# DLRM forward pass: embedding bags, pairwise dot products and MLPs

A Trainium2 kernel in raw Bass, and a series of changes to it. Each change is traced through the code, then its result is given.

A first phase gathers embedding rows table by table with GPSIMD, forms running sums on the vector and tensor engines, stores them to `sums`, and runs the bottom MLP alongside. A second phase walks 16 groups of 256 samples: GPSIMD fetches bag sums into `bags`, the tensor engine transposes them into `p_t`, forms dot products in `p_z`, transposes the pairs through `p_t` again and runs the top MLP through `p_m` and `p_acc`. The list `order` interleaves the MLP steps "M" and "P" of one group with the steps "T", "Z" and "R" of later groups, and the tensor, scalar and vector engines all walk the same list. The buffers `p_t`, `p_z` and `p_m` have two banks each, and the scalar and vector engines empty them. Counting semaphores such as `s_t`, `s_tfree`, `s_m` and `s_mfree`, whose awaited values are computed from group and step numbers, order the writes and reads between engines.

## The inputs

The reference program's inputs, by name, type and shape:

~~~text
r_lS_o: int32 [26, 4096]
r_lS_i: int32 [26, 4096]
L0_rec_dense_x: float32 [4096, 13]
L0_rec_emb_w: float32 [26, 6250, 128]
L0_rec_bot_w0: float32 [512, 13]
L0_rec_bot_b0: float32 [512]
L0_rec_bot_w1: float32 [256, 512]
L0_rec_bot_b1: float32 [256]
L0_rec_bot_w2: float32 [128, 256]
L0_rec_bot_b2: float32 [128]
L0_rec_top_w0: float32 [1024, 479]
L0_rec_top_b0: float32 [1024]
L0_rec_top_w1: float32 [1024, 1024]
L0_rec_top_b1: float32 [1024]
L0_rec_top_w2: float32 [512, 1024]
L0_rec_top_b2: float32 [512]
L0_rec_top_w3: float32 [256, 512]
L0_rec_top_b3: float32 [256]
L0_rec_top_w4: float32 [1, 256]
L0_rec_top_b4: float32 [1]
~~~

## The kernel

This version passes the check below. Parts that the changes do not touch are left out, as marked.

~~~python
import concourse.bass as bass
from concourse import mybir
from contextlib import ExitStack
import numpy as np
P = 128
TABLES = 26
BATCH = 4096
ROWS = 6250
D = 128
J = BATCH // P
TILES = BATCH // P
NF = TABLES + 1
SHIFTS = NF // 2
PAIRS = NF * SHIFTS
NONE = 1 << 20
TREE = BATCH.bit_length() - 1
DENSE = 13
BOT = [512, 256, 128]
TOP = [1024, 1024, 512, 256]
HALF = 12, 14
MB = 256
STEPS = BATCH // MB
ND = 15
NB = 256
GROUPS = BATCH // NB
CHUNK = 1024
CHUNKS = STEPS
PAIR_CHUNK = 13
SHORT = PAIRS - 2 * P
JQ = 8
QUARTERS = 4
class Chain:
    def __init__(self, engine, sem):
        self.engine, self.sem, self.base, self.n = engine, sem, 0, 0
    def round(self, r, per_round, before):
        self.base, self.n = r * per_round + before, 0
    def did(self, ins):
        self.n += 1
        ins.then_inc(self.sem, 1)
    def settle(self):
        self.engine.wait_ge(self.sem, self.base + self.n)
    def step(self, ins):
        self.did(ins)
        self.settle()
def view(t, offset, dims, partitions=P, start=0):
    whole = t[:]
    width = whole.ap[0][0]
    return bass.AP(whole.tensor, whole.offset + start * width + offset,
                   [[width, partitions]] + [list(d) for d in dims])
def rec_kernel(nc, offsets, indices, dense_t, emb, bw0, bw1, bw2, bbias, tw0x, tws, tw4, tbias, tb4, out):
# ... lines 51 to 54 left out
    ALU = mybir.AluOpType
    ACT = mybir.ActivationFunctionType
    AX = mybir.AxisListType
    sums = nc.dram_tensor("sums", [TABLES * BATCH, D], f32).ap()
    last_row = nc.dram_tensor("last_row", [TILES, P, TABLES], i32).ap()
    dense_out = nc.dram_tensor("dense_out", [P, BATCH], f32).ap()
    dense_part = nc.dram_tensor("dense_part", [STEPS, P, 8, MB], f32).ap()
    sums_v = sums.rearrange("(t p j) d -> t p (j d)", p=P, j=J)
    ctx = ExitStack()
    with ctx:
        def sb(name, shape, dt, c=ctx):
            return c.enter_context(nc.sbuf_tensor(name, shape, dt))
        def pb(name, shape, dt, c=ctx):
            return c.enter_context(nc.psum_tensor(name, shape, dt))
        def sem(name):
            return ctx.enter_context(nc.semaphore(name))
# ... lines 71 to 87 left out
        with ExitStack() as one:
# ... lines 89 to 140 left out
            def _(sp):
                idx_v = indices.rearrange("t (p j) -> p t j", j=J)
                for n, tables in enumerate((slice(0, 2), slice(2, TABLES))):
                    sp.dma_start(idx_raw[:, tables, :], idx_v[:, tables, :]).then_inc(s_idx[n], 16)
                sp.dma_start(off_i[:], offsets).then_inc(s_off, 16)
                sp.dma_start(bw0_sb[:], bw0).then_inc(s_bw, 16)
                sp.dma_start(bw1_sb[:], bw1.rearrange("(k p) o -> p k o", p=P)).then_inc(s_bw, 16)
                sp.dma_start(bw2_sb[:], bw2.rearrange("(k p) o -> p k o", p=P)).then_inc(s_bw, 16)
                sp.dma_start(bbias_sb[:], bbias).then_inc(s_bw, 16)
                sp.dma_start(bias_sb[:], tbias).then_inc(s_w0, 16)
                sp.dma_start(w4_sb[:], tw4).then_inc(s_w0, 16)
                sp.dma_start(b4_sb[:], tb4).then_inc(s_w0, 16)
                sp.dma_start(w0x_sb[:], tw0x).then_inc(s_w0, 16)
                sp.wait_ge(s_last, 1)
                sp.dma_start(last_row.rearrange("i p t -> p i t"), last_i[:]).then_inc(s_lasto, 16)
                sp.wait_ge(s_starts_i, 2)
                sp.wait_ge(s_lasto, 16)
                def stores(r, u):
                    for c in range(QUARTERS):
                        sp.wait_ge(s_summed[u], r * QUARTERS + c + 1)
                        sp.dma_start(sums_v[bass.ds(r * 2 + u, 1), :, bass.ts(c, JQ * D)].rearrange("a p n -> p (a n)"),
                                     rows[u][:, bass.ts(c, JQ), :].rearrange("p j d -> p (j d)")).then_inc(s_stored[u][c], 16)
                def pair(r, mlp):
                    for u in range(2):
                        if mlp:
                            step = r * 2 + u
                            if not isinstance(step, int) or step > 0:
                                sp.wait_ge(s_wlo, step)
                            sp.dma_start(w_raw[:], tws[bass.ds(step * P, P), :]).then_inc(s_wraw, 16)
                            if not isinstance(step, int) or step > 0:
                                sp.wait_ge(s_mm, step * ND)
                            sp.dma_start(xd[:], dense_t[:, bass.ds(step * MB, MB)]).then_inc(s_xd, 16)
                        stores(r, u)
                pair(0, True)
                with sp.Fori(1, STEPS // 2) as r:
                    pair(r, True)
                with sp.Fori(STEPS // 2, TABLES // 2) as r:
                    pair(r, False)
                sp.wait_ge(s_xo, 16 * STEPS)
                for u in range(2):
                    sp.wait_ge(s_part[u], 16 * 4 * STEPS)
                sp.wait_ge(s_w0, 64)
                for u in range(2):
                    for c in range(QUARTERS):
                        sp.wait_ge(s_stored[u][c], 16 * (TABLES // 2))
            @block.gpsimd
            def _(pool):
                pool.iota(table_base[:], pattern=[[ROWS, TABLES], [0, J]], base=0, channel_multiplier=0,
                          allow_small_or_imprecise_dtypes=True).then_inc(s_pool, 1)
                pool.iota(last_base[:], pattern=[[BATCH, TABLES]], base=-1, channel_multiplier=0,
                          allow_small_or_imprecise_dtypes=True).then_inc(s_pool, 1)
                pool.iota(column[:], pattern=[[1, P]], base=0, channel_multiplier=0,
                          allow_small_or_imprecise_dtypes=True).then_inc(s_pool, 1)
                pool.memset(ident[:], 0.0).then_inc(s_ident, 1)
                pool.memset(before[:], 1.0).then_inc(s_ident, 1)
                pool.memset(upto[:], 1.0).then_inc(s_ident, 1)
                pool.wait_ge(s_ident, 3)
                pool.affine_select(out=ident[:], in_=ident[:], compare_op=ALU.not_equal, fill=1.0,
                                   base=0, pattern=[[-1, P]], channel_multiplier=1).then_inc(s_masks, 1)
                pool.affine_select(out=before[:], in_=before[:], compare_op=ALU.is_gt, fill=0.0,
                                   base=0, pattern=[[1, P]], channel_multiplier=-1).then_inc(s_masks, 1)
                pool.affine_select(out=upto[:], in_=upto[:], compare_op=ALU.is_ge, fill=0.0,
                                   base=0, pattern=[[1, P]], channel_multiplier=-1).then_inc(s_masks, 1)
                def gather(r, u):
                    pool.wait_ge(s_idxnow[u], r + 1)
                    for j in range(J):
                        if j % JQ == 0 and not isinstance(r, int):
                            pool.wait_ge(s_stored[u][j // JQ], r * 16)
                            pool.sem_inc(s_filling, 1)
                        pool.indirect_dma_start(
                            out=rows[u][:, j, :], out_offset=None, in_=emb,
                            in_offset=bass.IndirectOffsetOnAxis(ap=idx_now[u][:, j:j + 1], axis=0)).then_inc(s_rows[u][j // JQ], 16)
                gather(0, 0)
                gather(0, 1)
                with pool.Fori(1, TABLES // 2) as r:
                    gather(r, 0)
                    gather(r, 1)
            @block.scalar
            def _(act):
                def dense_step(t):
                    if not isinstance(t, int) or t > 0:
                        act.wait_ge(s_xo, t * 16)
                    for n in range(7):
                        dst = hb0[:, n, :] if n < 4 else hb1[:, n - 4, :] if n < 6 else xo[:]
                        act.wait_ge(s_mm, t * ND + n + 1)
                        nc.scalar.activation(dst, p_mlp[:, n % 2, 0:MB], ACT.Relu,
                                             bias=bbias_sb[:, n:n + 1]).then_inc(s_ev, 1)
                    act.wait_ge(s_ev, t * ND + 7)
                    act.dma_start(dense_out[:, bass.ds(t * MB, MB)], xo[:]).then_inc(s_xo, 16)
                    for o in range(8):
                        n, u = 7 + o, o % 2
                        act.wait_ge(s_mm, t * ND + n + 1)
                        if o >= 2 or not isinstance(t, int) or t > 0:
                            act.wait_ge(s_part[u], (t * 4 + o // 2) * 16)
                        nc.scalar.activation(part[u][:], p_mlp[:, n % 2, 0:MB], ACT.Identity,
                                             bias=bias_sb[:, o:o + 1]).then_inc(s_ev, 1)
                        act.wait_ge(s_ev, t * ND + n + 1)
                        act.dma_start(dense_part[bass.ds(t, 1), :, o, :].rearrange("a p n -> p (a n)"), part[u][:]
                                      ).then_inc(s_part[u], 16)
                def split_hi(t):
                    act.wait_ge(s_wraw, t * 16 + 16)
                    nc.scalar.activation(w_hi[:, bass.ds(t, 1), :].rearrange("p a n -> p (a n)"), w_raw[:],
                                         ACT.Copy).then_inc(s_whi, 1)
                act.wait_ge(s_bw, 64)
                act.wait_ge(s_w0, 64)
                split_hi(0)
                dense_step(0)
                with act.Fori(1, STEPS) as t:
                    split_hi(t)
                    dense_step(t)
            @block.vector
            def _(dve):
# ... lines 253 to 268 left out
                def every(t, start, step):
                    return t[:, start:BATCH:step]
# ... lines 271 to 299 left out
                def hot(t):
                    hi = start_hi[:, bass.ds(t, 1), :].rearrange("p a n -> p (a n)")
                    lo = start_lo[:, bass.ds(t, 1), :].rearrange("p a n -> p (a n)")
                    nc.vector.tensor_tensor(hot_p[:], hi.unsqueeze(2).to_broadcast([P, TILES, P]),
                                            column[:].unsqueeze(1).to_broadcast([P, TILES, P]),
                                            ALU.is_equal).then_inc(s_hot, 1)
                    nc.vector.tensor_tensor(hot_j[:], lo.unsqueeze(2).to_broadcast([P, TILES, J]),
                                            column[:, 0:J].unsqueeze(1).to_broadcast([P, TILES, J]),
                                            ALU.is_equal).then_inc(s_hot, 1)
                def runs(t):
                    dve.wait_ge(s_hist, t + 1)
                    chain.did(nc.vector.tensor_scalar(same[:], p_start[:], -1.0, 1.0, ALU.mult, ALU.add))
                    chain.step(nc.vector.reduce_sum(starts[:], p_start[:], AX.X))
                    nc.vector.tensor_copy(starts_b[:], starts[:].to_broadcast([P, P])).then_inc(s_starts, 1)
                    chain.did(nc.vector.tensor_tensor_scan(begun[:], same[:], same[:], 1.0, ALU.mult, ALU.mult))
                    dve.wait_ge(s_runs, t + 1)
                    chain.step(nc.vector.tensor_copy(runs_upto[:], p_runs[:, P:P + 1]))
                    nc.vector.scalar_tensor_tensor(link_m[:], p_runs[:, 0:P], runs_upto[:], before[:],
                                                   ALU.is_equal, ALU.mult).then_inc(s_link, 1)
                def table(r, u):
# ... lines 320 to 334 left out
                    for j in range(J):
                        ins = nc.vector.scalar_tensor_tensor(rows[u][:, j, :], p_carry[:], begun[:, j:j + 1],
                                                             rows[u][:, j, :], ALU.mult, ALU.add)
                        if j % JQ == JQ - 1:
                            ins.then_inc(s_summed[u], 1)
                    if not (last_round and u == 1):
                        hot(t + 1)
                        dve.wait_ge(s_summed[u], (r + 1) * QUARTERS)
                        runs(t + 1)
                def split_lo(t):
                    dve.wait_ge(s_whi, t + 1)
                    nc.vector.tensor_tensor(w_lo[:, bass.ds(t, 1), :].rearrange("p a n -> p (a n)"), w_raw[:],
                                            w_hi[:, bass.ds(t, 1), :].rearrange("p a n -> p (a n)").bitcast(f32),
                                            ALU.subtract).then_inc(s_wlo, 1)
                hot(0)
# ... lines 350 to 352 left out
                for start, stop in ((0, STEPS // 2), (STEPS // 2, TABLES // 2 - 1)):
                    with dve.Fori(start, stop) as r:
                        chain.round(r, per_round, chained)
                        for u in range(2):
# ... lines 357 to 364 left out
            def _(pe):
                pe.wait_ge(s_tree, 1)
                pe.wait_ge(s_masks, 3)
                for n in range(4):
                    if n >= 2:
                        pe.wait_ge(s_trc, n - 1)
                    src = first if n % 2 == 0 else end
                    for m in range(16):
                        i = 16 * (n // 2) + m
# ... lines 374 to 376 left out
                def runs(t):
                    pe.wait_ge(s_hot, (t + 1) * 2)
                    for i in range(TILES):
                        ins = nc.tensor.matmul(p_start[:], hot_p[:, i, :], hot_j[:, i, :],
                                               start=(i == 0), stop=(i == TILES - 1))
                    ins.then_inc(s_hist, 1)
                    pe.wait_ge(s_starts, t + 1)
                    nc.tensor.matmul(p_runs[:, 0:P], starts_b[:], before[:], start=True, stop=True)
                    nc.tensor.matmul(p_runs[:, P:P + 1], upto[:], starts_b[:, 0:1], start=True, stop=True
                                     ).then_inc(s_runs, 1)
                def carry(t, u):
                    pe.wait_ge(s_link, t + 1)
                    pe.wait_ge(s_scan, t + 1)
                    nc.tensor.matmul(p_carry[:], link_m[:], rows[u][:, J - 1, :], start=True, stop=True
                                     ).then_inc(s_carry, 1)
                def dense_step(t, tiles):
                    if tiles[0] == 0:
                        pe.wait_ge(s_xd, t * 16 + 16)
                    for n in tiles:
                        bank = p_mlp[:, n % 2, 0:MB]
                        at = {0: 0, 1: 0, 4: 4, 5: 4, 6: 6, 7: 7}.get(n, n - 1)
                        if not isinstance(t, int) or t * ND + at > 0:
                            pe.wait_ge(s_ev, t * ND + at)
                        if n < 4:
                            ins = nc.tensor.matmul(bank, bw0_sb[:, bass.ts(n, P)], xd[:], start=True, stop=True)
                        elif n < 6:
                            for k in range(4):
                                ins = nc.tensor.matmul(bank, bw1_sb[:, k, bass.ts(n - 4, P)], hb0[:, k, :],
                                                       start=(k == 0), stop=(k == 3))
                        elif n < 7:
                            for k in range(2):
                                ins = nc.tensor.matmul(bank, bw2_sb[:, k, :], hb1[:, k, :],
                                                       start=(k == 0), stop=(k == 1))
                        else:
                            ins = nc.tensor.matmul(bank, w0x_sb[:, bass.ts(n - 7, P)], xo[:], start=True, stop=True)
                        ins.then_inc(s_mm, 1)
                def pair(r, mlp, last=False):
                    for u in range(2):
                        carry(r * 2 + u, u)
                        if mlp:
                            dense_step(r * 2 + u, range(7))
                        if not (last and u):
                            runs(r * 2 + u + 1)
                        if mlp:
                            dense_step(r * 2 + u, range(7, ND))
                runs(0)
                pe.wait_ge(s_bw, 64)
                pe.wait_ge(s_w0, 64)
                pair(0, True)
                with pe.Fori(1, STEPS // 2) as r:
                    pair(r, True)
                with pe.Fori(STEPS // 2, TABLES // 2 - 1) as r:
                    pair(r, False)
                pair(TABLES // 2 - 1, False, last=True)
        with ExitStack() as two:
            bags = [sb(f"bags{b}", [P, HALF[b], D], f32, two) for b in range(2)]
# ... lines 433 to 435 left out
            pairs = sb("pairs", [P, PAIRS], f32, two)
            dense_h = sb("dense_h", [P, 8, NB], f32, two)
            top_in = [sb(f"top_in_{part}", [P, 3, NB], f32r, two) for part in ("hi", "lo")]
            act_a = [sb(f"act_a_{part}", [P, 8, NB], f32r, two) for part in ("hi", "lo")]
            act_b = [sb(f"act_b_{part}", [P, 2, NB], f32r, two) for part in ("hi", "lo")]
            act_3 = sb("act_3", [P, 2, NB], f32, two)
            whole = [sb(f"whole{u}", [P, NB], f32, two) for u in range(2)]
            fetch_row = [sb(f"fetch_row{a}", [P, TABLES], i32, two) for a in range(2)]
            dense_in = sb("dense_in", [P, NB], f32, two)
            prob = sb("prob", [1, NB], f32, two)
            p_t = pb("p_t", [P, 2, 4, P], f32, two)
            p_z = pb("p_z", [P, 2, 512], f32, two)
            p_m = pb("p_m", [P, 2, 512], f32, two)
            p_acc = pb("p_acc", [P, 2, 2, NB], f32, two)
            s_row = [sem(f"s_row{a}") for a in range(2)]
            s_fetch2 = sem("s_fetch2")
            s_bags = [sem(f"s_bags{b}") for b in range(2)]
            s_zero = [sem(f"s_zero{b}") for b in range(2)]
            s_dense, s_part_in, s_featx, s_pad = sem("s_dense"), sem("s_part_in"), sem("s_featx"), sem("s_pad")
            s_t, s_tfree = sem("s_t"), sem("s_tfree")
            s_z, s_zact, s_zdve, s_zt, s_dt, s_pairs = (
                sem("s_z"), sem("s_zact"), sem("s_zdve"), sem("s_zt"), sem("s_dt"), sem("s_pairs"))
            s_r, s_rhi, s_rlo = sem("s_r"), sem("s_rhi"), sem("s_rlo")
            s_m, s_sum, s_mfree, s_acc, s_accfree = (
                sem("s_m"), sem("s_sum"), sem("s_mfree"), sem("s_acc"), sem("s_accfree"))
            s_hi, s_lo = sem("s_hi"), sem("s_lo")
            s_out = sem("s_out")
            NT, NZ = (TABLES + 3) // 4, P // 16
            mlp = [("M", 0, (o, 0)) for o in range(8)] + [("M", 1, (0, 0)), ("M", 1, (0, 1))]
            for o in range(1, 8):
                mlp += [("M", 1, (o, 0)), ("M", 1, (o, 1)), ("P", o - 1, None)]
            mlp += [("P", 7, None), ("M", 3, (0, 0)), ("M", 3, (1, 0)), ("M", 4, (0, 0))]
            ahead = {slot: [] for slot in range(len(mlp))}
            LEAD = {}
            for kind, a, slots in (("T", 0, (-3, -3, -1, 0, 2, 4, 6)), ("Z", 0, (7, 8, 9, 10, 10, 11, 12, 13)),
                                   ("T", 1, (14, 15, 16, 17, 18, 19, 20)), ("R", 0, (17,)),
                                   ("Z", 1, (21, 22, 23, 25, 26, 27, 29, 30)), ("R", 1, (34,))):
                for c, slot in enumerate(slots):
                    ahead[slot % len(mlp)].append((kind, a, c))
                    LEAD[kind, a, c] = 2 if slot < 0 else 1
            order = [step for slot, m in enumerate(mlp) for step in ahead[slot] + [m]]
            NM = 19
            M_BEFORE = (0, 8, None, 16, 18)
            K_TILES = (3, 8, None, 4, 2)
            PARTS = (1, 2, None, 1, 1)
            ring = [step for step in order if step[0] in "TR"]
            BANK = {step: n % 2 for n, step in enumerate(ring)}
            LAST_IN_BANK = {step: (ring[n - 2], LEAD[step] - LEAD[ring[n - 2]] + (0 if n >= 2 else 1))
                            for n, step in enumerate(ring)}
            NS = 20
            def steps(handlers, g):
                for kind, x, y in order:
                    group = g + LEAD.get((kind, x, y), 0)
                    if not isinstance(g, int) or 0 <= group < GROUPS:
                        handlers[kind](group, x, y)
            def rounds(engine, handlers):
                for g in (-2, -1, 0):
                    steps(handlers, g)
                with engine.Fori(1, GROUPS - 2) as g:
                    steps(handlers, g)
                for g in (GROUPS - 2, GROUPS - 1):
                    steps(handlers, g)
            def wait(engine, semaphore, value):
                if not isinstance(value, int) or value > 0:
                    engine.wait_ge(semaphore, value)
            def tables_of(c):
                return range(4 * c, min(4 * c + 4, TABLES))
            block = two.enter_context(nc.Block())
            @block.sync
            def _(sp):
                def inputs(g):
                    tile = g * 2 if isinstance(g, int) else sp.snap(g * 2)
                    for a in range(2):
                        wait(sp, s_t, (tile + (a - 1)) * NT)
                        sp.dma_start(fetch_row[a][:], last_row[bass.ds(tile + a, 1), :, :].rearrange("a p t -> p (a t)")
                                     ).then_inc(s_row[a], 16)
                        if a == 0:
                            wait(sp, s_featx, g * 2)
                            sp.dma_start(dense_in[:], dense_out[:, bass.ds(g * NB, NB)]).then_inc(s_dense, 16)
                def dense_parts(g):
                    wait(sp, s_sum, g * 8)
                    sp.dma_start(dense_h[:].rearrange("p o n -> p (o n)"),
                                 dense_part[bass.ds(g, 1), :, :, :].rearrange("a p o n -> p (a o n)")
                                 ).then_inc(s_part_in, 16)
                inputs(0)
                inputs(1)
                dense_parts(0)
                with sp.Fori(2, GROUPS) as g:
                    dense_parts(g - 1)
                    inputs(g)
                dense_parts(GROUPS - 1)
            @block.gpsimd
            def _(pool):
                def fetch(g, a):
                    pool.wait_ge(s_row[a], (g + 1) * 16)
                    for b in range(2):
                        pool.wait_ge(s_zero[b], g * 2 + (a + 1))
                        if not isinstance(g, int):
                            pool.sem_inc(s_fetch2, 1)
                        for n in range(HALF[b]):
                            t = HALF[0] * b + n
                            pool.indirect_dma_start(
                                out=bags[b][:, n, :], out_offset=None, in_=sums,
                                in_offset=bass.IndirectOffsetOnAxis(ap=fetch_row[a][:, t:t + 1], axis=0),
                                bounds_check=TABLES * BATCH - 1, oob_is_err=False).then_inc(s_bags[b], 16)
                fetch(0, 0)
                fetch(0, 1)
                with pool.Fori(1, GROUPS) as g:
                    fetch(g, 0)
                    fetch(g, 1)
            @block.tensor
            def _(pe):
                def bank_free(g, step):
                    (kind, a, c), back = LAST_IN_BANK[step]
                    while isinstance(g, int) and g - back >= GROUPS:
                        g -= back
                        (kind, a, c), back = LAST_IN_BANK[kind, a, c]
                    if kind == "T":
                        wait(pe, s_tfree, (g - back) * (2 * NT) + (a * NT + c + 1))
                    else:
                        wait(pe, s_rlo, (g - back) * 2 + (a + 1))
                def transposes(g, a, c):
                    i = g * 2 + a
                    if c in (0, 3):
                        pe.wait_ge(s_bags[c // 3], (i + 1) * (16 * HALF[c // 3]))
                    bank_free(g, ("T", a, c))
                    for n, t in enumerate(tables_of(c)):
                        ins = nc.tensor.transpose(p_t[:, BANK["T", a, c], n, :], bags[0 if t < HALF[0] else 1][:, t if t < HALF[0] else t - HALF[0], :], ident[:])
                    ins.then_inc(s_t, 1)
                def dot(g, a, c):
                    if c == 0:
                        pe.wait_ge(s_tfree, g * (2 * NT) + (a + 1) * NT)
                        pe.wait_ge(s_featx, g * 2 + a + 1)
                    wait(pe, s_zact, g * (2 * NZ) + a * NZ + c - 1)
                    wait(pe, s_zdve, g * (2 * NZ) + a * NZ + c - 1)
                    for n in range(4):
                        four = feat_t[:, bass.ts(4 * c + n, 4), :]
                        ins = nc.tensor.matmul(p_z[:, c % 2, bass.ts(n, 4 * NF)],
                                               four.rearrange("p i f -> p (i f)"), four[:, :, 0:NF],
                                               start=True, stop=True)
                    ins.then_inc(s_z, 1)
                def pair_transposes(g, a, _):
                    pe.wait_ge(s_pairs, g * 2 + a + 1)
                    bank_free(g, ("R", a, 0))
                    for n in range(3):
                        width = min(P, PAIRS - n * P)
                        ins = nc.tensor.transpose(p_t[0:width, BANK["R", a, 0], n, :], pairs[:, n * P:n * P + width], ident[:])
                    ins.then_inc(s_r, 1)
                def in_parts(out_ap, w, x, start, stop, shared=False):
                    nc.tensor.matmul(out_ap, w[0], x[0], start=start, stop=False, skip_group_check=shared)
                    nc.tensor.matmul(out_ap, w[0], x[1], start=False, stop=False, skip_group_check=shared)
                    return nc.tensor.matmul(out_ap, w[1], x[0], start=False, stop=stop, skip_group_check=shared)
                def product(g, layer, tile_part):
                    o, part = tile_part
                    m = M_BEFORE[layer] + o
                    bank = p_m[0:1 if layer == 4 else P, m % 2, 0:NB]
                    if part == 0:
                        last = {0: NM - 1, 1: NM - 2}.get(m, m - 2)
                        at = g - 1 if m < 2 else g
                        if last < 8:
                            wait(pe, s_sum, at * 8 + last + 1)
                        else:
                            wait(pe, s_mfree, at * (NM - 8) + (last - 7))
                    if layer == 0 and o == 0:
                        pe.wait_ge(s_rlo, g * 2 + 2)
                    K = K_TILES[layer]
                    for k in range(part * K // PARTS[layer], (part + 1) * K // PARTS[layer]):
                        if o == 0 and layer == 1:
                            pe.wait_ge(s_lo, g * NS + k + 1)
                        if o == 0 and layer == 3:
                            pe.wait_ge(s_lo, g * NS + 16 + k + 1)
                        if layer == 4 and k == 0:
                            pe.wait_ge(s_mfree, g * (NM - 8) + NM - 9)
                        if layer == 4:
                            ins = nc.tensor.matmul(bank, w4_sb[:, k:k + 1], act_3[:, k, :],
                                                   start=(k == 0), stop=(k == K - 1))
                            continue
                        height = SHORT if layer == 0 and k == 2 else P
                        chunk, at = {0: (PAIR_CHUNK + k, o * P), 1: (k, o * P), 3: (12, k * TOP[3] + o * P)}[layer]
                        x = top_in if layer == 0 else act_a
                        ins = in_parts(bank, [w[0:height, chunk, at:at + P] for w in (w_hi, w_lo)],
                                       [half[0:height, k, :] for half in x], k == 0, k == K - 1)
                    if k == K - 1:
                        ins.then_inc(s_m, 1)
                def layer_2(g, k, _):
                    pe.wait_ge(s_lo, g * NS + 8 + k + 1)
                    if k == 0:
                        wait(pe, s_accfree, g * 4)
                    for o in range(4):
                        at = (k % 2) * TOP[2] + o * P
                        ins = in_parts(p_acc[:, o // 2, o % 2, :], [w[:, 8 + k // 2, at:at + P] for w in (w_hi, w_lo)],
                                       [half[:, k % 2, :] for half in act_b], k == 0 and o % 2 == 0, k == 7, True)
                        if k == 7:
                            ins.then_inc(s_acc, 1)
                pe.wait_ge(s_pad, 1)
                rounds(pe, {"T": transposes, "Z": dot, "R": pair_transposes, "M": product, "P": layer_2})
            def drop_dots(engine_copy, g, a, c, side):
                for i in (2 * side, 2 * side + 1):
                    ins = engine_copy(
                        view(dots, 4 * c, [[1, 4], [32, NF]], 32, 32 * i),
                        view(p_z, 512 * (c % 2) + i * NF, [[4 * NF, 4], [1, NF]], 32, 32 * i))
                return ins
            @block.scalar
            def _(act):
                def features(g, a, c):
                    n = len(tables_of(c))
                    act.wait_ge(s_t, g * (2 * NT) + a * NT + c + 1)
                    if c == 0:
                        wait(act, s_z, g * (2 * NZ) + a * NZ)
                    nc.scalar.activation(
                        view(feat_t, 1 + 4 * c, [[1, n], [32, 4], [P, 32]]),
                        p_t[:, BANK["T", a, c], 0:n, :].rearrange("p n (i s) -> p n i s", i=4),
                        ACT.Copy).then_inc(s_tfree, 1)
                def dots_out(g, a, c):
                    act.wait_ge(s_z, g * (2 * NZ) + a * NZ + c + 1)
                    if c == 0:
                        wait(act, s_zt, g * 2 + a)
                    drop_dots(lambda o, i: nc.scalar.activation(o, i, ACT.Copy), g, a, c, 0).then_inc(s_zact, 1)
                def pairs_hi(g, a, _):
                    act.wait_ge(s_r, g * 2 + a + 1)
                    wait(act, s_m, (g - 1) * NM + 8)
                    bank = BANK["R", a, 0]
                    nc.scalar.activation(top_in[0][:, 0:2, bass.ts(a, P)], p_t[:, bank, 0:2, :], ACT.Copy)
                    nc.scalar.activation(top_in[0][0:SHORT, 2, bass.ts(a, P)], p_t[0:SHORT, bank, 2, :], ACT.Copy
                                         ).then_inc(s_rhi, 1)
                def layer_out(g, layer, tile_part):
                    o, part = tile_part
                    if part < PARTS[layer] - 1:
                        return
                    m = M_BEFORE[layer] + o
                    if layer == 0:
                        act.wait_ge(s_sum, g * 8 + o + 1)
                        nc.scalar.activation(act_a[0][:, o, :], whole[o % 2][:], ACT.Relu).then_inc(s_hi, 1)
                        return
                    act.wait_ge(s_m, g * NM + m + 1)
                    bank = p_m[:, m % 2, 0:NB]
                    if layer == 1:
                        split_out(g, bank, bias_sb[:, 8 + o:9 + o], act_b[0][:, o % 2, :], 8 + o, s_mfree)
                    elif layer == 3:
                        nc.scalar.activation(act_3[:, o, :], bank, ACT.Relu, bias=bias_sb[:, 20 + o:21 + o]
                                             ).then_inc(s_mfree, 1)
                    else:
                        wait(act, s_out, g * 16)
                        nc.scalar.activation(prob[:], bank[0:1, :], ACT.Sigmoid, bias=b4_sb[:]).then_inc(s_mfree, 1)
                        act.wait_ge(s_mfree, (g + 1) * (NM - 8))
                        act.dma_start(out[bass.ds(g * NB, NB), :].rearrange("b a -> a b"), prob[:]).then_inc(s_out, 16)
                def split_out(g, bank, bias, hi, n, free):
                    wait(act, s_lo, g * NS + n - 1)
                    nc.scalar.activation(whole[n % 2][:], bank, ACT.Relu, bias=bias)
                    nc.scalar.activation(hi, bank, ACT.Relu, bias=bias).then_inc(free, 1)
                def layer_2_out(g, k, _):
                    if k < 7:
                        return
                    for o in range(4):
                        act.wait_ge(s_acc, g * 4 + 2 * (o // 2) + 2)
                        split_out(g, p_acc[:, o // 2, o % 2, :], bias_sb[:, 16 + o:17 + o], act_a[0][:, o, :],
                                  16 + o, s_accfree)
                rounds(act, {"T": features, "Z": dots_out, "R": pairs_hi, "M": layer_out, "P": layer_2_out})
                act.wait_ge(s_out, 16 * GROUPS)
            @block.vector
            def _(dve):
                def features(g, a, c):
                    if c == 0:
                        if a == 0:
                            dve.wait_ge(s_dense, g * 16 + 16)
                        wait(dve, s_z, g * (2 * NZ) + a * NZ)
                        nc.vector.tensor_copy(view(feat_t, 0, [[32, 4], [P, 32]]),
                                              dense_in[:, bass.ts(a, P)].rearrange("p (i s) -> p i s", i=4)
                                              ).then_inc(s_featx, 1)
                    if c in (2, NT - 1):
                        b = 0 if c == 2 else 1
                        dve.wait_ge(s_t, g * (2 * NT) + a * NT + c + 1)
                        nc.vector.memset(bags[b][:], 0.0).then_inc(s_zero[b], 1)
                def dots_out(g, a, c):
                    dve.wait_ge(s_z, g * (2 * NZ) + a * NZ + c + 1)
                    if c == 0:
                        wait(dve, s_zt, g * 2 + a)
                    drop_dots(nc.vector.tensor_copy, g, a, c, 1).then_inc(s_zdve, 1)
                    if c == NZ - 1:
# ... lines 715 to 721 left out
                        dve.wait_ge(s_dt, n)
                        wait(dve, s_r, n - 1)
                        nc.vector.tensor_copy(pairs[:].rearrange("p (k n) -> p k n", n=NF),
                                              view(dots_t, 32, [[32, SHIFTS], [33, NF]])).then_inc(s_pairs, 1)
                def pairs_lo(g, a, _):
                    bank = BANK["R", a, 0]
                    dve.wait_ge(s_rhi, g * 2 + a + 1)
                    nc.vector.tensor_tensor(top_in[1][:, 0:2, bass.ts(a, P)], p_t[:, bank, 0:2, :],
                                            top_in[0][:, 0:2, bass.ts(a, P)].bitcast(f32), ALU.subtract)
                    nc.vector.tensor_tensor(top_in[1][0:SHORT, 2, bass.ts(a, P)], p_t[0:SHORT, bank, 2, :],
                                            top_in[0][0:SHORT, 2, bass.ts(a, P)].bitcast(f32), ALU.subtract
                                            ).then_inc(s_rlo, 1)
                def lower(lo, hi, n):
                    nc.vector.tensor_tensor(lo, whole[n % 2][:], hi.bitcast(f32), ALU.subtract).then_inc(s_lo, 1)
                def layer_0_lower(g, o):
                    dve.wait_ge(s_hi, g * 8 + o + 1)
                    nc.vector.scalar_tensor_tensor(act_a[1][:, o, :], whole[o % 2][:], 0.0,
                                                   act_a[0][:, o, :].bitcast(f32), ALU.max, ALU.subtract
                                                   ).then_inc(s_lo, 1)
                def layer_out(g, layer, tile_part):
                    o, part = tile_part
                    if layer == 0:
                        if o == 0:
                            dve.wait_ge(s_part_in, g * 16 + 16)
                        dve.wait_ge(s_m, g * NM + o + 1)
                        wait(dve, s_lo, g * NS + o - 1)
                        nc.vector.tensor_tensor(whole[o % 2][:], p_m[:, o % 2, 0:NB], dense_h[:, o, :], ALU.add
                                                ).then_inc(s_sum, 1)
                        if o > 0:
                            layer_0_lower(g, o - 1)
                        if o == 7:
                            layer_0_lower(g, o)
                    elif layer == 1 and part == 1:
                        dve.wait_ge(s_mfree, g * (NM - 8) + o + 1)
                        lower(act_b[1][:, o % 2, :], act_b[0][:, o % 2, :], 8 + o)
                def layer_2_out(g, k, _):
                    if k == 7:
                        for o in range(4):
                            dve.wait_ge(s_accfree, g * 4 + o + 1)
                            lower(act_a[1][:, o, :], act_a[0][:, o, :], 16 + o)
                nc.vector.memset(feat_t[:, :, NF:32], 0.0).then_inc(s_pad, 1)
                for b in range(2):
                    nc.vector.memset(bags[b][:], 0.0).then_inc(s_zero[b], 1)
                rounds(dve, {"T": features, "Z": dots_out, "R": pairs_lo, "M": layer_out, "P": layer_2_out})
def kernel(r_lS_o, r_lS_i, L0_rec_dense_x, L0_rec_emb_w,
           L0_rec_bot_w0, L0_rec_bot_b0, L0_rec_bot_w1, L0_rec_bot_b1, L0_rec_bot_w2, L0_rec_bot_b2,
           L0_rec_top_w0, L0_rec_top_b0, L0_rec_top_w1, L0_rec_top_b1, L0_rec_top_w2, L0_rec_top_b2,
           L0_rec_top_w3, L0_rec_top_b3, L0_rec_top_w4, L0_rec_top_b4):
    import concourse.bacc as bacc
    from concourse.bass_utils import run_bass_kernel_spmd
    def cols(*biases):
        return np.concatenate([np.reshape(b, (-1, P)).T for b in biases], axis=1)
    order = []
    for k in range(1, SHIFTS + 1):
        for n in range(NF):
            hi, lo = max(n, (n + k) % NF), min(n, (n + k) % NF)
            order.append(P + hi * (hi - 1) // 2 + lo)
    w0, w1, w2, w3 = (np.asarray(w) for w in (L0_rec_top_w0, L0_rec_top_w1, L0_rec_top_w2, L0_rec_top_w3))
    chunks = np.concatenate([
# ... lines 781 to 802 left out
    args = [nc.dram_tensor(name, a.shape, mybir.dt.from_np(a.dtype), kind="ExternalInput").ap()
            for name, a in arrays.items()]
    out = nc.dram_tensor("out", (BATCH, 1), mybir.dt.float32, kind="ExternalOutput").ap()
# ... lines 806 to 809 left out
~~~

## The check

Each version is built for the chip and then run in the instruction-level simulator with its race detector on. The run must end, and the outputs must be finite and agree with the reference within bounds. A version can fail by a data race (a PSUM bank conflict among them), a semaphore race, a deadlock, NaN or inf, wrong values, a read of memory that it has not written, or a refusal by the build. The simulator fills memory that was never written with NaN and refuses most reads of bytes that still belong to an earlier tile.

## Change 1, to the kernel above

~~~diff
--- before.py
+++ after.py
@@ -464,20 +464,22 @@
             mlp = [("M", 0, (o, 0)) for o in range(8)] + [("M", 1, (0, 0)), ("M", 1, (0, 1))]
             for o in range(1, 8):
                 mlp += [("M", 1, (o, 0)), ("M", 1, (o, 1)), ("P", o - 1, None)]
-            mlp += [("P", 7, None), ("M", 3, (0, 0)), ("M", 3, (1, 0)), ("M", 4, (0, 0))]
+            mlp += [("P", 7, None)] + [("M", 3, (o, k)) for k in range(4) for o in range(2)] + [("M", 4, (0, 0))]
             ahead = {slot: [] for slot in range(len(mlp))}
             LEAD = {}
-            for kind, a, slots in (("T", 0, (-3, -3, -1, 0, 2, 4, 6)), ("Z", 0, (7, 8, 9, 10, 10, 11, 12, 13)),
-                                   ("T", 1, (14, 15, 16, 17, 18, 19, 20)), ("R", 0, (17,)),
-                                   ("Z", 1, (21, 22, 23, 25, 26, 27, 29, 30)), ("R", 1, (34,))):
+            for kind, a, slots in (("T", 0, (-9, -9, 0, 3, 4, 5, 6)), ("Z", 0, (7, 8, 9, 10, 11, 12, 13, 14)),
+                                   ("T", 1, (15, 16, 17, 18, 19, 20, 21)), ("R", 0, (19,)),
+                                   ("Z", 1, (22, 23, 24, 25, 26, 27, 28, 29)), ("R", 1, (36,))):
                 for c, slot in enumerate(slots):
                     ahead[slot % len(mlp)].append((kind, a, c))
                     LEAD[kind, a, c] = 2 if slot < 0 else 1
             order = [step for slot, m in enumerate(mlp) for step in ahead[slot] + [m]]
             NM = 19
+            BANK_M = [m % 2 for m in range(NM - 1)] + [(NM - 2) % 2]
+            LAST_IN_M = [NM - 3, NM - 1] + list(range(NM - 3)) + [NM - 2]
             M_BEFORE = (0, 8, None, 16, 18)
             K_TILES = (3, 8, None, 4, 2)
-            PARTS = (1, 2, None, 1, 1)
+            PARTS = (1, 2, None, 4, 1)
             ring = [step for step in order if step[0] in "TR"]
             BANK = {step: n % 2 for n, step in enumerate(ring)}
             LAST_IN_BANK = {step: (ring[n - 2], LEAD[step] - LEAD[ring[n - 2]] + (0 if n >= 2 else 1))
~~~

The change splits layer 3 into four parts whose two output tiles alternate in `mlp`, moves the slots of the transpose, dot and pair steps, and adds the tables `BANK_M` and `LAST_IN_M`. Two things are to be checked: whether the two interleaved layer 3 sums keep separate `p_m` banks until `s_m` is signalled, and whether `bank_free` still waits for the last reader of each `p_t` bank.

After `("P", 7, None)` at slot 31, layer 3 fills slots 32 to 39 with `o` alternating, and layer 4 is slot 40. `product` uses `m % 2`, so `m` = 16 sums in bank 0 and `m` = 17 in bank 1. Each part is one `k`; `start` comes at `k == 0`, `s_m` at `k == K - 1`. By the Trainium skill's "PSUM — Partial Sum Buffer" a starting matmul clears bits in its own bank only. `layer_out` skips parts 0 to 2, then reads by `m % 2` after `s_m`. Layer 4 awaits `s_mfree` at `g * 11 + 10`, so both sums are read first. No line reads `BANK_M` or `LAST_IN_M`.

`ring` has 16 steps, from `("T", 0, 2)` at slot 0 to `("R", 1, 0)` at slot 36, so banks alternate across rounds. `("T", 0, 2)` awaits `("T", 0, 1)` of its group. `("T", 0, 3)` awaits `("R", 1, 0)` one group back; in group 0 that wait is skipped, but `s_tfree` at 2 has already covered `("T", 0, 0)`. `("R", 1, 0)` awaits `("T", 0, 0)` one group later; for group 15 the `while` loop steps to `("T", 1, 5)` of group 15. Every awaited step stands earlier. Each tile's dots, slots 7 to 14 and 22 to 29, still lie between its last "T" step and the next tile's first, and the pair steps at 19 and 36 follow them.

Verdict: it passes the check.

Result: the version passed the check.

## Change 2, to the kernel above

~~~diff
--- before.py
+++ after.py
@@ -466,13 +466,11 @@
                 mlp += [("M", 1, (o, 0)), ("M", 1, (o, 1)), ("P", o - 1, None)]
             mlp += [("P", 7, None), ("M", 3, (0, 0)), ("M", 3, (1, 0)), ("M", 4, (0, 0))]
             ahead = {slot: [] for slot in range(len(mlp))}
-            LEAD = {}
-            for kind, a, slots in (("T", 0, (-3, -3, -1, 0, 2, 4, 6)), ("Z", 0, (7, 8, 9, 10, 10, 11, 12, 13)),
-                                   ("T", 1, (14, 15, 16, 17, 18, 19, 20)), ("R", 0, (17,)),
-                                   ("Z", 1, (21, 22, 23, 25, 26, 27, 29, 30)), ("R", 1, (34,))):
+            for kind, a, slots in (("T", 0, (0, 1, 2, 4, 5, 6, 8)), ("Z", 0, (10, 11, 12, 13, 14, 15, 16, 17)),
+                                   ("T", 1, (18, 19, 20, 21, 22, 23, 24)), ("R", 0, (21,)),
+                                   ("Z", 1, (25, 26, 27, 28, 29, 30, 32, 32)), ("R", 1, (33,))):
                 for c, slot in enumerate(slots):
-                    ahead[slot % len(mlp)].append((kind, a, c))
-                    LEAD[kind, a, c] = 2 if slot < 0 else 1
+                    ahead[slot].append((kind, a, c))
             order = [step for slot, m in enumerate(mlp) for step in ahead[slot] + [m]]
             NM = 19
             M_BEFORE = (0, 8, None, 16, 18)
@@ -480,21 +478,26 @@
             PARTS = (1, 2, None, 1, 1)
             ring = [step for step in order if step[0] in "TR"]
             BANK = {step: n % 2 for n, step in enumerate(ring)}
-            LAST_IN_BANK = {step: (ring[n - 2], LEAD[step] - LEAD[ring[n - 2]] + (0 if n >= 2 else 1))
-                            for n, step in enumerate(ring)}
+            LAST_IN_BANK = {step: (ring[n - 2], 0 if n >= 2 else 1) for n, step in enumerate(ring)}
             NS = 20
-            def steps(handlers, g):
+            def steps(kind_inter, kind_mlp, handlers, g):
                 for kind, x, y in order:
-                    group = g + LEAD.get((kind, x, y), 0)
-                    if not isinstance(g, int) or 0 <= group < GROUPS:
-                        handlers[kind](group, x, y)
-            def rounds(engine, handlers):
-                for g in (-2, -1, 0):
-                    steps(handlers, g)
-                with engine.Fori(1, GROUPS - 2) as g:
-                    steps(handlers, g)
-                for g in (GROUPS - 2, GROUPS - 1):
-                    steps(handlers, g)
+                    if kind in "MP" and kind_mlp:
+                        handlers[kind](g, x, y)
+                    if kind in "TZR" and kind_inter:
+                        handlers[kind](g + 1, x, y)
+            def rounds(engine, handlers, round_start=None):
+                for g in (-1, 0):
+                    if round_start:
+                        round_start(g, True)
+                    steps(True, g >= 0, handlers, g)
+                with engine.Fori(1, GROUPS - 1) as g:
+                    if round_start:
+                        round_start(g, True)
+                    steps(True, True, handlers, g)
+                if round_start:
+                    round_start(GROUPS - 1, False)
+                steps(False, True, handlers, GROUPS - 1)
             def wait(engine, semaphore, value):
                 if not isinstance(value, int) or value > 0:
                     engine.wait_ge(semaphore, value)
@@ -547,9 +550,6 @@
             def _(pe):
                 def bank_free(g, step):
                     (kind, a, c), back = LAST_IN_BANK[step]
-                    while isinstance(g, int) and g - back >= GROUPS:
-                        g -= back
-                        (kind, a, c), back = LAST_IN_BANK[kind, a, c]
                     if kind == "T":
                         wait(pe, s_tfree, (g - back) * (2 * NT) + (a * NT + c + 1))
                     else:
~~~

The change drops `LEAD`, so every transpose, dot and pair step runs exactly one group ahead of the MLP, with new slots, a rewritten `rounds` and a shorter `bank_free`. Two things are to be checked: whether `LAST_IN_BANK` names the latest earlier use of each `p_t` bank across the round boundary, and whether the order in `steps` lets every engine's waits be met from the first round to the last.

`ring` has 16 steps: `("T", 0, 0)` is n = 0, `("R", 0, 0)` n = 11 and `("R", 1, 0)` n = 15. All run for group `g + 1` in round `g`, so a bank's previous user is two places earlier: in the same group for n >= 2, one group back for n = 0 and 1. `("T", 0, 0)` awaits `s_tfree` at 14g and `("T", 0, 1)` awaits `s_rlo` at 2g; both are zero for group 0, when the banks are unused. `back` is never negative, so no group beyond 15 is named.

In a round the first tile's "T" steps take slots 0 to 8 and its dots 10 to 17; the second tile's take 18 to 24 and 25 to 32, and `("R", 1, 0)` takes 33. Each `s_tfree`, `s_z` and `s_pairs` wait therefore follows its producer, and layer 0 finds `s_rlo` raised in the preceding round. `inputs(g)`, needed in round g-1, awaits `s_t` and `s_featx` of group g-1; from g = 2 on, `dense_parts(g - 1)` before it awaits `s_sum` of group g-2. All three come from round g-2. Rounds -1 to 14 feed groups 0 to 15, and rounds 0 to 15 finish them.

Verdict: it passes the check.

Result: the version passed the check.

## Change 3, to the kernel above

~~~diff
--- before.py
+++ after.py
@@ -475,9 +475,11 @@
                     LEAD[kind, a, c] = 2 if slot < 0 else 1
             order = [step for slot, m in enumerate(mlp) for step in ahead[slot] + [m]]
             NM = 19
+            BANK_M = [m % 2 for m in range(NM - 1)] + [(NM - 2) % 2]
+            LAST_IN_M = [NM - 3, NM - 1] + list(range(NM - 3)) + [NM - 2]
             M_BEFORE = (0, 8, None, 16, 18)
             K_TILES = (3, 8, None, 4, 2)
-            PARTS = (1, 2, None, 1, 1)
+            PARTS = (1, 2, None, 4, 1)
             ring = [step for step in order if step[0] in "TR"]
             BANK = {step: n % 2 for n, step in enumerate(ring)}
             LAST_IN_BANK = {step: (ring[n - 2], LEAD[step] - LEAD[ring[n - 2]] + (0 if n >= 2 else 1))
@@ -668,7 +670,7 @@
                         nc.scalar.activation(act_a[0][:, o, :], whole[o % 2][:], ACT.Relu).then_inc(s_hi, 1)
                         return
                     act.wait_ge(s_m, g * NM + m + 1)
-                    bank = p_m[:, m % 2, 0:NB]
+                    bank = p_m[:, BANK_M[m], 0:NB]
                     if layer == 1:
                         split_out(g, bank, bias_sb[:, 8 + o:9 + o], act_b[0][:, o % 2, :], 8 + o, s_mfree)
                     elif layer == 3:
~~~

The change adds `BANK_M` and `LAST_IN_M`, sets the layer 3 entry of `PARTS` to 4, and makes the scalar engine's `layer_out` choose its `p_m` bank through `BANK_M`. Two things are to be checked: whether `layer_out` reads the bank that `product` writes for every `m`, and whether the layer 3 entries in `mlp` cover every part that `PARTS` implies, so that `s_m` and `s_mfree` reach their awaited counts.

`BANK_M` equals `m % 2` for `m` = 0 to 17 and is 1 for `m` = 18. `product` keeps `m % 2`, so layer 4 is written to bank 0 while `layer_out` is told to read bank 1. That is a fault, but `act.wait_ge(s_m, g * NM + m + 1)` stands before the read, and the counts below show that it never passes.

`mlp` still holds only `("M", 3, (0, 0))` and `("M", 3, (1, 0))`. With four parts and `K` = 4, `product` runs `k` = 0 alone; `k == K - 1` is false, so `m` = 16 and 17 add nothing to `s_m`. `layer_out` returns at `if part < PARTS[layer] - 1:` since 0 < 3, so `s_mfree` gains nothing either. In group 0 `s_m` stops at 16 and `s_mfree` at layer 1's 8.

For layer 4 the tensor engine has `last` = 16 and awaits `s_mfree` at 9. The scalar engine's next increment of it is its own layer 4 step, which awaits `s_m` at 19. The tensor engine would raise `s_m` only after its wait, so neither moves, and the vector engine stalls on `s_m` for group 1.

Verdict: it deadlocks.

Result: the version deadlocked.

~~~text
DeadlockException: Deadlock detected!
simulate(): machine quiescent with 6 timeline(s) still parked — deadlock:
  Core 0: PE waits for ACT, ACT waits for PE.
  The program has branches, so an instruction said to be still to come may never run.
  Core 0: PE is stuck at I-3899 (EventSemaphore, just before kernel.py:612): s_mfree (Sem176) is 8 and must be >= 9. ACT I-5896 (Activation, kernel.py:681) would add 1, but ACT is stuck at it; 27 more instructions would add to it.
  Core 0: ACT is stuck at I-5896 (Activation, kernel.py:681): s_m (Sem174) is 16 and must be >= 19. PE I-3901 (Matmult, kernel.py:612) would add 1, but comes 2 instructions after I-3899, where PE is stuck; 51 more instructions would add to it.
[cut]
~~~

## Change 4, on top of change 1

~~~diff
--- before.py
+++ after.py
@@ -467,9 +467,9 @@
             mlp += [("P", 7, None)] + [("M", 3, (o, k)) for k in range(4) for o in range(2)] + [("M", 4, (0, 0))]
             ahead = {slot: [] for slot in range(len(mlp))}
             LEAD = {}
-            for kind, a, slots in (("T", 0, (-9, -9, 0, 3, 4, 5, 6)), ("Z", 0, (7, 8, 9, 10, 11, 12, 13, 14)),
-                                   ("T", 1, (15, 16, 17, 18, 19, 20, 21)), ("R", 0, (19,)),
-                                   ("Z", 1, (22, 23, 24, 25, 26, 27, 28, 29)), ("R", 1, (36,))):
+            for kind, a, slots in (("T", 0, (-9, -9, -1, 0, 3, 5, 6)), ("Z", 0, (8, 9, 10, 11, 12, 13, 14, 15)),
+                                   ("T", 1, (16, 17, 18, 19, 20, 21, 22)), ("R", 0, (20,)),
+                                   ("Z", 1, (23, 24, 25, 26, 27, 28, 29, 30)), ("R", 1, (40,))):
                 for c, slot in enumerate(slots):
                     ahead[slot % len(mlp)].append((kind, a, c))
                     LEAD[kind, a, c] = 2 if slot < 0 else 1
@@ -590,9 +590,9 @@
                 def product(g, layer, tile_part):
                     o, part = tile_part
                     m = M_BEFORE[layer] + o
-                    bank = p_m[0:1 if layer == 4 else P, m % 2, 0:NB]
+                    bank = p_m[0:1 if layer == 4 else P, BANK_M[m], 0:NB]
                     if part == 0:
-                        last = {0: NM - 1, 1: NM - 2}.get(m, m - 2)
+                        last = LAST_IN_M[m]
                         at = g - 1 if m < 2 else g
                         if last < 8:
                             wait(pe, s_sum, at * 8 + last + 1)
@@ -670,7 +670,7 @@
                         nc.scalar.activation(act_a[0][:, o, :], whole[o % 2][:], ACT.Relu).then_inc(s_hi, 1)
                         return
                     act.wait_ge(s_m, g * NM + m + 1)
-                    bank = p_m[:, m % 2, 0:NB]
+                    bank = p_m[:, BANK_M[m], 0:NB]
                     if layer == 1:
                         split_out(g, bank, bias_sb[:, 8 + o:9 + o], act_b[0][:, o % 2, :], 8 + o, s_mfree)
                     elif layer == 3:
~~~

The change makes `product` and the scalar engine's `layer_out` take `p_m` banks from `BANK_M`, takes the preceding bank user from `LAST_IN_M`, and shifts several slots. Two things are to be checked: whether `LAST_IN_M` names the latest earlier user of each bank, the layer 4 product and the next group's first two included, and whether `bank_free` protects `p_t` where `("T", 0, 2)` and `("R", 1, 0)` share a slot.

`BANK_M` gives `m % 2` up to 17 and bank 1 for `m` = 18, and `product` and `layer_out` both index it. `LAST_IN_M` maps 0 to 16, 1 to 18, 2 through 17 to `m - 2`, and 18 to 17. In bank 1 the users run 17, 18, then the next group's 1; in bank 0 they run 16, then the next group's 0. The eleven `s_mfree` increments per group come in the order of `m`, so `m` = 18 awaits `g * 11 + 10`, and the next group's 0 and 1 await that group's 9th and 11th. The vector engine reads `o % 2` for layer 0, the same bank.

Slot 40 holds `("T", 0, 2)`, then `("R", 1, 0)`: n = 14 in bank 0 and n = 15 in bank 1. The first awaits `("T", 0, 0)` of its own group; the second awaits `("T", 0, 1)` one group later, run at slot 32 of the same round. For group 15 that names group 16, and the `while` loop steps to `("T", 1, 6)` of group 15, `s_tfree` at 224 = 16 * 14. In the next round `("T", 0, 3)` awaits `("T", 0, 2)`, and `("T", 0, 4)` awaits `s_rlo` of that `("R", 1, 0)`. Each tile's dots, slots 8 to 15 and 23 to 30, still lie between its last "T" step and the next tile's first.

Verdict: it passes the check.

Result: the version passed the check.

## Change 5, to the kernel above

~~~diff
--- before.py
+++ after.py
@@ -547,9 +547,6 @@
             def _(pe):
                 def bank_free(g, step):
                     (kind, a, c), back = LAST_IN_BANK[step]
-                    while isinstance(g, int) and g - back >= GROUPS:
-                        g -= back
-                        (kind, a, c), back = LAST_IN_BANK[kind, a, c]
                     if kind == "T":
                         wait(pe, s_tfree, (g - back) * (2 * NT) + (a * NT + c + 1))
                     else:
~~~

The change removes from `bank_free` the loop that steps back to an earlier bank user when the recorded one belongs to a group at or beyond `GROUPS`. Two things are to be checked: whether inside the `Fori` rounds `LAST_IN_BANK` still gives the latest user of each `p_t` bank, and whether every `s_tfree` and `s_rlo` value awaited in the final rounds is reached by steps that run.

`("T", 0, 1)` at slot 32 is n = 13 in `ring` and `("R", 1, 0)` at slot 34 is n = 15, both in bank 1. Their `LEAD` values are 2 and 1, so the pair step has `back` = -1, the only negative one: it awaits the transposes of one group later, run in the same round. In the `Fori` rounds `g` is 1 to 13, so that group is `g + 2`, at most 15. It exists and runs earlier in the round, and the removed loop tested `isinstance(g, int)`, so these rounds keep correct waits.

Round 14 is unrolled and runs `("R", 1, 0)` for group 15. `bank_free` now awaits `("T", 0, 1)` of group 16: `s_tfree` at 16 * 14 + 2 = 226. `steps` drops group 16 through `0 <= group < GROUPS`, and `features` adds one per "T" step, 16 * 14 = 224 in all.

The tensor engine stops before that step's `ins.then_inc(s_r, 1)`, so `s_r` stays at 31. `pairs_hi` awaits 32 and does not raise `s_rhi` to 32, for which `pairs_lo` waits. No step remains that adds to `s_tfree`.

Verdict: it deadlocks.

Result: the version deadlocked.

~~~text
DeadlockException: Deadlock detected!
simulate(): machine quiescent with 13 timeline(s) still parked — deadlock:
  The program has branches, so an instruction said to be still to come may never run.
  Core 0: PE is stuck at I-5305 (Matmult, kernel.py:579): s_tfree (Sem164) is 224 and must be >= 226. Everything found on this core that adds to it has run; ACT I-6406 (Activation, kernel.py:642) is the last in program order.
  Core 0: DVE is stuck at I-7235 (TensorTensor, kernel.py:726): s_rhi (Sem172) is 31 and must be >= 32. ACT I-6471 (Activation, kernel.py:656) would add 1, but comes 2 instructions after I-6469, where ACT is stuck.
[cut]
~~~

## Change 6, on top of change 4

~~~diff
--- before.py
+++ after.py
@@ -469,7 +469,7 @@
             LEAD = {}
             for kind, a, slots in (("T", 0, (-9, -9, -1, 0, 3, 5, 6)), ("Z", 0, (8, 9, 10, 11, 12, 13, 14, 15)),
                                    ("T", 1, (16, 17, 18, 19, 20, 21, 22)), ("R", 0, (20,)),
-                                   ("Z", 1, (23, 24, 25, 26, 27, 28, 29, 30)), ("R", 1, (40,))):
+                                   ("Z", 1, (23, 24, 25, 26, 27, 28, 29, 30)), ("R", 1, (39,))):
                 for c, slot in enumerate(slots):
                     ahead[slot % len(mlp)].append((kind, a, c))
                     LEAD[kind, a, c] = 2 if slot < 0 else 1
@@ -508,9 +508,11 @@
                 def inputs(g):
                     tile = g * 2 if isinstance(g, int) else sp.snap(g * 2)
                     for a in range(2):
-                        wait(sp, s_t, (tile + (a - 1)) * NT)
-                        sp.dma_start(fetch_row[a][:], last_row[bass.ds(tile + a, 1), :, :].rearrange("a p t -> p (a t)")
-                                     ).then_inc(s_row[a], 16)
+                        if not isinstance(g, int) or g > 0:
+                            sp.wait_ge(s_t, (tile + (a - 1)) * NT)
+                            sp.dma_start(fetch_row[a][:],
+                                         last_row[bass.ds(tile + a, 1), :, :].rearrange("a p t -> p (a t)")
+                                         ).then_inc(s_row[a], 16)
                         if a == 0:
                             wait(sp, s_featx, g * 2)
                             sp.dma_start(dense_in[:], dense_out[:, bass.ds(g * NB, NB)]).then_inc(s_dense, 16)
~~~

The change moves `("R", 1, 0)` from slot 40 to slot 39 and makes `inputs` issue the `fetch_row` loads only for groups after the first. Two things are to be checked: whether `bank_free` orders the `p_t` banks correctly with that step ahead of `("T", 0, 2)`, and whether `s_row` reaches the count that `fetch(0, a)` awaits, with `fetch_row` then holding the first group's rows of `last_row`.

With slot 39, `("R", 1, 0)` becomes n = 14 in bank 0 and `("T", 0, 2)` n = 15 in bank 1. The pair step awaits `("T", 0, 0)` one group later, or for group 15, through the `while` loop, `("T", 1, 5)` at `s_tfree` 223. `("T", 0, 2)` awaits `("T", 0, 1)` of its group, `("T", 0, 3)` awaits `s_rlo` at 2g, and `("T", 0, 4)` awaits `("T", 0, 2)`. Each names the bank's previous user, save `("T", 0, 3)` of group 0, whose wait is skipped after `s_tfree` at 2 has covered `("T", 0, 0)`, so this place holds.

`s_row[a]` is raised only by the `fetch_row` load in `inputs`, and `inputs(0)` now skips it, since `g` is the integer 0. It issues the `dense_in` load alone. `inputs(1)` then starts with `sp.wait_ge(s_t, (tile + (a - 1)) * NT)`, which is (2 - 1) * 7 = 7.

Seven on `s_t` means all "T" steps of the first tile. The first of them awaits `s_bags[0]` at 16 * 12 = 192, which the gathers of `fetch(0, 0)` raise. `fetch(0, 0)` first awaits `s_row[0]` at 16, and the only load that can raise it stands behind the sync engine's wait on `s_t`. The circle closes before any bag is fetched.

Verdict: it deadlocks.

Result: the version deadlocked.

~~~text
DeadlockException: Deadlock detected!
simulate(): machine quiescent with 64 timeline(s) still parked — deadlock:
  core 0 I-2724: parked on SemWait { wait: SyncWait { sync_type: semaphore, id: 163, ant_name: Some("s_t"), wait_mode: sem_ge_imm, wait_value: Some(7), wait_reg: None }, receive_overhead_ns: 0 }
  core 0 I-2780: parked on SemWait { wait: SyncWait { sync_type: semaphore, id: 152, ant_name: Some("s_row0"), wait_mode: sem_ge_imm, wait_value: Some(16), wait_reg: None }, receive_overhead_ns: 8 }
  core 0 I-3128: parked on DeviceAcquire { device: Engine { engine: PE, component: WAIT_STAGE }, role: OTHER, parts: DeviceParts { mask: 65535, mode: 0 } }
[cut]
~~~
